# A change to a kernel

A Trainium2 kernel in raw Bass. Each change is traced through the code before it is run; then its result is given, and at the end why.

## The inputs

The reference program's inputs, by name, type and shape:

~~~text
L0_attn_hidden_states: float32 [1, 2048, 256]
L0_attn_in_proj_w: float32 [256, 8512]
L0_attn_conv_w: float32 [4352, 4]
L0_attn_conv_b: float32 [4352]
L0_attn_dt_bias: float32 [64]
L0_attn_A_log: float32 [64]
L0_attn_D_param: float32 [64]
L0_attn_norm_w: float32 [4096]
L0_attn_out_proj_w: float32 [4096, 256]
L0_ffn_lut: float32 [16]
L0_ffn_gate_idx: int32 [688, 256]
L0_ffn_up_idx: int32 [688, 256]
L0_ffn_down_idx: int32 [256, 688]
~~~

## The kernel

This version passes the check below. Parts that the changes do not touch are left out, as marked.

~~~python
from contextlib import ExitStack
import concourse.bass as bass
from concourse import mybir
F32 = mybir.dt.float32
F32R = mybir.dt.float32r
I32 = mybir.dt.int32
ALU = mybir.AluOpType
ACT = mybir.ActivationFunctionType
P = 128
L = 2048
D = 256
KT = D // P
INTER = 688
MT = -(-INTER // P)
LUT = 16
H, HP, N = 64, 64, 128
DI = H * HP
TT = 512
NT = L // TT
CH = P
NC = L // CH
CPT = TT // CH
PAIRS = H // 2
TAPS = 4
EPS = 1e-5
def split_matmul(nc, out, l_hi, l_lo, r_hi, r_lo, start, stop, skip=False):
    nc.tensor.matmul(out, l_hi, r_hi, start=start, stop=False, skip_group_check=skip)
    nc.tensor.matmul(out, l_hi, r_lo, start=False, stop=False, skip_group_check=skip)
    return nc.tensor.matmul(out, l_lo, r_hi, start=False, stop=stop, skip_group_check=skip)
# ... lines 30 to 35 stand in the diff
        self.sg, self.h, self.hi, self.lo = sg, h, hi, lo
        self.gate_done = sem(name + "_gate_done")
        self.up_done = sem(name + "_up_done")
        self.silu_done = sem(name + "_silu_done")
# ... lines 40 to 45 stand in the diff
        T, m = divmod(k, MT)
        if m == 0:
            pe.wait_ge(self.ready, KT * (T + 1))
        for what, b, done in (("gate", 2 * (k % 2), self.gate_done), ("up", 2 * (k % 2) + 1, self.up_done)):
            if what == "up" and m == MT - 1:
                break
            if k >= 2:
                pe.wait_ge(self.h_done, k - 1)
            for kt in range(KT):
                cols = slice(T * TT, (T + 1) * TT)
                last = split_matmul(self.nc, self.bank(b), self.w[what + "_hi"][:, kt, m * P:(m + 1) * P],
                                    self.w[what + "_lo"][:, kt, m * P:(m + 1) * P], self.xh[:, kt, cols],
                                    self.xl[:, kt, cols], start=(kt == 0), stop=(kt == KT - 1))
# ... lines 59 to 68 stand in the diff
                                start=(m == 0 and s % 2 == 0), stop=(m == MT - 1), skip=True)
        last.then_inc(self.down_done, 1)
    def scalar_silu(self, act, k):
        act.wait_ge(self.gate_done, k + 1)
        if k >= 2:
            act.wait_ge(self.h_done, k - 1)
        self.nc.scalar.activation(self.sg[:, k % 2, :], self.bank(2 * (k % 2)), ACT.Silu).then_inc(self.silu_done, 1)
    def scalar_hi(self, act, k):
# ... lines 77 to 84 stand in the diff
        self.nc.gpsimd.tensor_tensor(self.lo[:, k % 3, :], self.h[:, k % 2, :], self.hi[:, k % 3, :].bitcast(F32),
# ... lines 86 to 93 stand in the diff
            return
        dve.wait_ge(self.up_done, ups(k))
        self.nc.vector.tensor_tensor(self.h[:, k % 2, :], self.bank(2 * (k % 2) + 1), self.sg[:, k % 2, :],
                                     ALU.mult).then_inc(self.h_done, 1)
    def vector_add(self, dve, T):
        dve.wait_ge(self.down_done, MT * (T + 1))
        for b in range(2):
            rows = self.x[:, T * CPT + 2 * b:T * CPT + 2 * b + 2, :]
            last = self.nc.vector.scalar_tensor_tensor(rows, self.bank(4 + b).rearrange("p (s d) -> p s d", s=2), 0.5,
                                                       rows, ALU.mult, ALU.add)
        last.then_inc(self.x_done, 1)
class TileNorm:
    def __init__(self, nc, name, sem, sb, x, xn, xT_hi, xT_lo, banks, ident):
        self.nc, self.x, self.xn, self.hi, self.lo, self.banks, self.ident = nc, x, xn, xT_hi, xT_lo, banks, ident
# ... lines 108 to 113 left out
        self.step = sem(name + "_step")
        self.steps = 0
        self.var_ready = sem(name + "_var_ready")
        self.sd_ready = sem(name + "_sd_ready")
        self.normed = sem(name + "_normed")
        self.turned = sem(name + "_turned")
        self.hi_done = sem(name + "_hi_done")
        self.lo_done = sem(name + "_lo_done")
# ... lines 122 to 142 left out
    def vector_rstd(self, dve, n, first, last):
        nc, c = self.nc, slice(first, last)
# ... lines 145 to 155 left out
    def normalise_of(self, s):
        self.nc.vector.tensor_scalar(self.xn[:, s % CPT, :], self.x[:, s, :], self.mv[:, s, 0:1],
                                     self.rs[:, s:s + 1], ALU.subtract, ALU.mult).then_inc(self.normed, 1)
    def tensor_turn(self, pe, T, banks=None):
# ... lines 160 to 167 left out
    def scalar_hi(self, act, T, banks=None):
        banks = banks or self.banks
        act.wait_ge(self.turned, T + 1)
        for kt in range(KT):
            self.nc.scalar.activation(self.hi[:, kt, T * TT:(T + 1) * TT], banks[kt],
                                      ACT.Copy).then_inc(self.hi_done, 1)
    def vector_lo(self, dve, T, banks=None):
# ... lines 175 to 177 left out
    def lo_of(self, dve, T, kt, banks=None):
        banks = banks or self.banks
        dve.wait_ge(self.hi_done, KT * T + kt + 1)
        self.nc.vector.tensor_tensor(self.lo[:, kt, T * TT:(T + 1) * TT], banks[kt],
                                     self.hi[:, kt, T * TT:(T + 1) * TT].bitcast(F32),
                                     ALU.subtract).then_inc(self.lo_done, 1)
def macaron(nc, x, w_in, conv_w, conv_b, dt_bias, a_log, d_param, norm_w, w_out, lut, gate_idx, up_idx, down_idx, out):
# ... lines 185 to 189 left out
    sem = lambda name: ctx.enter_context(nc.semaphore(name))
# ... lines 191 to 193 left out
    x1_dram = nc.dram_tensor("x1_scratch", (P, NC, D), F32, kind="Internal").ap()
    cum_dram = nc.dram_tensor("cum_scratch", (H, L), F32, kind="Internal").ap()
    e_dram = nc.dram_tensor("e_scratch", (H, L), F32, kind="Internal").ap()
    ffn_w_shapes = {"gate": [P, KT, MT * P], "up": [P, KT, MT * P], "down": [P, MT, D]}
# ... lines 198 to 200 left out
    psum = ctx.enter_context(nc.psum_tensor("psum", [P, 8, TT], F32))
    bank = lambda b: psum[:, b, :]
# ... lines 203 to 215 left out
    idx = {"gate": sb("gate_idx_sb", [P, MT, D], I32), "up": sb("up_idx_sb", [P, MT, D], I32),
# ... lines 217 to 239 left out
    for n in ("down_hi", "down_lo"):
# ... lines 241 to 251 left out
    x3 = sbu("x_res3", [P, NC, D], F32)
# ... lines 253 to 257 left out
    picked = sbu("picked", [P, 2, MT * D], F32)
# ... lines 259 to 263 left out
    wo_raw = sb("wo_raw", [P, 2, D], F32)
# ... lines 265 to 268 left out
    wo_hi = sb("wo_hi", [P, GP, D], F32R)
    wo_lo = sb("wo_lo", [P, GP, D], F32R)
# ... lines 271 to 274 left out
    f_h = sb("ffn1_hidden", [P, 2, TT], F32)
    f_hi = sb("ffn1_hidden_hi", [P, 3, TT], F32R)
    f_lo = sb("ffn1_hidden_lo", [P, 3, TT], F32R)
    x_res = sb("x_res1", [P, NC, D], F32)
    xn = sb("xn1", [P, CPT, D], F32)
# ... lines 280 to 287 left out
    ln1 = TileNorm(nc, "ln1", sem, sb, x_res, xn, xT_hi, xT_lo, [bank(6), bank(7)], ident)
    ln2 = TileNorm(nc, "ln2", sem, sb, x_res, xn, xT_hi, xT_lo, [bank(6), bank(7)], ident)
# ... lines 290 to 296 left out
    ln3 = TileNorm(nc, "ln3", sem, sbs, x3, None, xT_hi, xT_lo, [bank(6), bank(7)], ident)
    small.close()
    sbu("small_tables", [P, TT], F32)
    xn3 = sbu("xn3", [P, CPT, D], F32)
# ... lines 301 to 303 left out
    ffn2 = TickFfn(nc, "ffn2", sem, bank, x3, xT_hi, xT_lo, ln3.lo_done, w3, f3_sg, f3_h, f3_hi, f3_lo)
# ... lines 305 to 310 left out
    xdt = sb("xdt", [P, 2, CPT, 2, HP], F32)
    xend = sb("xend", [P, CPT, 2, HP], F32)
    inner = sb("inner", [P, 2, CPT - 1, 2, HP], F32)
    carry = sb("carry", [P, 2, GP, 2, HP], F32)
# ... lines 315 to 322 left out
    names = ("lut_in pad_done const_done picked_done picked_used w_hi_done w_lo_done spilled "
             "gate_done up_done silu_done h_done f_hi_done f_lo_done down_done x_done x1_out "
# ... lines 325 to 328 left out
    (lut_in, pad_done, const_done, picked_done, picked_used, w_hi_done, w_lo_done, spilled,
     gate_done, up_done, silu_done, h_done, f_hi_done, f_lo_done, down_done, x_done, x1_out,
     w_small_in, w_small_hi, w_small_lo, w_dt_pad, vec_in, conv_in, chan_in, a_ready, cum_out,
     bc_proj, bc_evac, bc_step, bc_done, bc_ready, B_turned, B_tok_done, CB_psum, CB_done,
     dt_proj, zT_done, z_turned, dt_step, na_ready, ez_ready, ez1_ready, ln_ready, dA_ready, cum_psum, total_psum,
     cum_ready, end_ready, decays_done, cum_turned, cumT_done) = [sem(n) for n in names.split()]
    x_in = [sem(f"x_in{g}") for g in range(NT)]
    idx_in = {n: sem(n + "_idx_in") for n in ORDER}
    names = ("x_proj x_evac conv_step conv_done xs_done g_proj g_evac sg_done x_turned xdt_done xend_done "
             "states_done scan_step off_done off_scaled relu_done exp_done M_done diag_done v_done hid_done sq_done squares_done "
             "out_done mixed_done xw_hi_done xw_lo_done gw_hi_done gw_lo_done wo_done")
    (x_proj, x_evac, conv_step, conv_done, xs_done, g_proj, g_evac, sg_done, x_turned, xdt_done, xend_done,
     states_done, scan_step, off_done, off_scaled, relu_done, exp_done, M_done, diag_done, v_done, hid_done, sq_done, squares_done,
     out_done, mixed_done, xw_hi_done, xw_lo_done, gw_hi_done, gw_lo_done, wo_done) = [sem("loop_" + n) for n in names.split()]
    cum_in, xw_in, wo_in = [[sem(f"{n}{i}") for i in range(2)] for n in ("cum_in", "xw_in", "wo_in")]
    e_in, gw_in = [sem(f"e_in{i}") for i in range(2)], sem("gw_in")
    x1_in, w_back, wd_back, rows_out = sem("x1_in"), sem("w_back"), sem("wd_back"), sem("rows_out")
    sums_psum, rms_var, rms_sd_ready, rms_step = sem("sums_psum"), sem("rms_var"), sem("rms_sd_ready"), sem("rms_step")
# ... lines 347 to 352 stand in the diff
    DT_BANKS, Z_BANK = (3, 3, 2, 4), 3
    CUM_BANKS, TOTAL_BANKS, ROW_BANKS = (3, 7), (3, 6), ((3, 2), (6, 7))
    gate_bank = lambda k: 2 * k % 3
    up_bank = lambda k: (2 * k + 1) % 3
    AHEAD = 8
    G_TICKS = (4, 7)
    WO_TICKS = (5, 6, 12, 15)
    X_SLOTS = (5, 7, 7, 9)
    G_SLOTS = (6, 8)
    def dec_psum(n):
        return psum[:, dec_bank[n]:dec_bank[n] + 3, :].rearrange("p b c -> p (b c)")
    def beside(part):
        return w["gate" + part][:, :, (MT - 1) * P + HP:(MT - 1) * P + HP + TAIL]
    def up_tail(part):
        return w["up" + part][:, :, (MT - 1) * P:INTER].bitcast(F32)
    def tile(t):
        return slice(t * TT, (t + 1) * TT)
    def by_chunk(b):
        return bank(b).rearrange("p (c h) -> p c h", h=H)
    def batch(b):
        return slice(b * BC_CH, (b + 1) * BC_CH)
# ... lines 374 to 388 left out
    def rms_chunks(n):
        first, last = ((0, 1), (1, 3), (3, NT))[n]
        return slice(first * CPT, last * CPT)
# ... lines 392 to 397 left out
    def per_chunk_head(table, v):
        j, t = at_slot(v)
        p = pair_of(v)
        return table[:, t * CPT:(t + 1) * CPT, 2 * p:2 * p + 2].unsqueeze(3).to_broadcast([P, CPT, 2, HP])
# ... lines 402 to 406 left out
    with nc.Block() as block:
        @block.sync
        def _(sp):
# ... lines 410 to 437 left out
                    sp.wait_ge(xw_lo_done, p - 1)
                sp.dma_start(xw_raw[:, p % 2], w_in_t[:, :, col:col + P]).then_inc(xw_in[p % 2], 16)
            def load_g_weights(q):
                half = GP * P // 2
                if q >= 1:
                    sp.wait_ge(gw_lo_done, q)
                sp.dma_start(gw_raw[:], w_in_t[:, :, q * half:(q + 1) * half]).then_inc(gw_in, 16)
            def load_wo(p):
                if p >= 2:
                    sp.wait_ge(wo_lo_done, p - 1)
                sp.dma_start(wo_raw[:, p % 2], w_out[p * P:(p + 1) * P, :]).then_inc(wo_in[p % 2], 16)
            def spill(i):
                sp.wait_ge(w_hi_done, i + 1)
# ... lines 451 to 456 stand in the diff
                sp.wait_ge(x_done, T + 1)
                sp.dma_start(x1_dram[:, T * CPT:(T + 1) * CPT, :], x_res[:, T * CPT:(T + 1) * CPT, :]).then_inc(x1_out, 16)
            def store_rows(b):
                sp.wait_ge(cumT_done, BATCH * 2 * (b + 1))
                for i in range(BATCH):
                    sp.dma_start(cum_dram[:, tile(b * BATCH + i)], zT[0:H, i, :]).then_inc(cum_out, 16)
                    sp.dma_start(e_dram[:, tile(b * BATCH + i)], eT[0:H, i, :]).then_inc(cum_out, 16)
            def rows_stored(v):
                return 16 * 2 * BATCH * (at_slot(v)[1] // BATCH + 1)
            def load_cum(v):
                head = 2 * pair_of(v)
                if v == 0:
                    sp.wait_ge(down_done, FFN_TICKS)
# ... lines 470 to 477 left out
            def load_e(v):
                head = 2 * pair_of(v)
                sp.wait_ge(off_scaled, nth(v - 2))
                for h in range(2):
                    sp.dma_start(e_row[h * HP:(h + 1) * HP, v % 2, :],
                                 e_dram[head + h:head + h + 1, tile(at_slot(v)[1])].partition_broadcast(HP)
# ... lines 484 to 508 left out
            for s in range(-8, ALL):
# ... lines 510 to 529 left out
                if s < 0 or g == GROUPS - 1:
                    continue
# ... lines 532 to 546 left out
            for part in ("down_hi", "down_lo"):
                sp.dma_start(w3[part][:].bitcast(F32), w_dram[part]).then_inc(wd_back, 16)
            for T in range(NT):
                sp.wait_ge(ffn2.x_done, T + 1)
                sp.dma_start(out_rows[:, T * CPT:(T + 1) * CPT, :],
                             x3[:, T * CPT:(T + 1) * CPT, :]).then_inc(rows_out, 16)
            sp.wait_ge(rows_out, 16 * NT)
        @block.scalar
        def _(act):
            def weights_hi(i):
                act.wait_ge(picked_used, (i + 1) * LUT)
                nc.scalar.activation(w[ORDER[i] + "_hi"][:].rearrange("p a b -> p (a b)"), dec_psum(ORDER[i]),
                                     ACT.Copy).then_inc(w_hi_done, 1)
            def ffn_hi(k):
# ... lines 561 to 567 stand in the diff
                    act.wait_ge(h_done, k - 1)
                nc.scalar.activation(f_sg[:, k % 2, :], bank(gate_bank(k)), ACT.Silu).then_inc(silu_done, 1)
            def split_x_hi(p):
                act.wait_ge(xw_in[p % 2], (p // 2 + 1) * 16)
                act.wait_ge(picked_used, len(ORDER) * LUT)
                j = p % GP
                nc.scalar.activation(xw_hi[:, :, j * P:(j + 1) * P], xw_raw[:, p % 2], ACT.Copy).then_inc(xw_hi_done, 1)
            def split_g_hi(q):
                cols = slice(q % 2 * 2 * P, (q % 2 + 1) * 2 * P)
                act.wait_ge(gw_in, (q + 1) * 16)
                act.wait_ge(picked_used, len(ORDER) * LUT)
                nc.scalar.activation(gw_hi[:, :, cols], gw_raw[:], ACT.Copy).then_inc(gw_hi_done, 1)
            def scale_wo(p):
                act.wait_ge(wo_in[p % 2], (p // 2 + 1) * 16)
                act.wait_ge(chan_in, 64)
                act.wait_ge(w_small_lo, 2)
                nc.scalar.activation(wo_raw[:, p % 2, :], wo_raw[:, p % 2, :], ACT.Copy,
                                     scale=norm_sb[:, p:p + 1]).then_inc(wo_done, 1)
                act.wait_ge(wo_done, p + 1)
                nc.scalar.activation(wo_hi[:, p % GP, :], wo_raw[:, p % 2, :], ACT.Copy).then_inc(wo_hi_done, 1)
            def evac_bc(T, banks):
                for bc in range(2):
# ... lines 590 to 595 left out
                    nc.scalar.activation(to, bank(banks[bc]), ACT.Identity, bias=bias_bc[:, bc:bc + 1],
# ... lines 597 to 602 left out
            def evac_B_tok(T, b):
                act.wait_ge(B_turned, T + 1)
                nc.scalar.activation(B_tok[:, T * CPT:(T + 1) * CPT, :], bank(b).rearrange("p (c n) -> p c n", n=N),
                                     ACT.Copy).then_inc(B_tok_done, 1)
# ... lines 607 to 624 left out
            def rows(b):
                for i in range(BATCH):
                    act.wait_ge(cum_turned, b * BATCH + i + 1)
                    nc.scalar.activation(zT[0:H, i, :], psum[0:H, ROW_BANKS[b][i], :], ACT.Copy).then_inc(cumT_done, 1)
# ... lines 629 to 643 left out
            def after_hi(k):
                if k < GP:
                    split_x_hi(k)
                elif k in G_TICKS:
                    split_g_hi(G_TICKS.index(k))
                elif k in WO_TICKS:
# ... lines 650 to 666 left out
                if k == 23:
                    silu_bc(2)
                    rows(0)
# ... lines 670 to 705 left out
            def evac_g(v, how=ACT.Copy):
                act.wait_ge(g_proj, nth(v))
                act.wait_ge(hid_done, nth(v - 8))
                nc.scalar.activation(sg[:, v % 8, :], bank(G_BANK), how).then_inc(g_evac, 1)
# ... lines 710 to 728 left out
            def evac_x(v):
                act.wait_ge(x_proj, nth(v))
                act.wait_ge(v_done, nth(v - 7))
                nc.scalar.activation(xs[:, v % 7, :], bank(X_BANK + v % 2), ACT.Identity,
# ... lines 733 to 742 left out
            nc.scalar.activation(w_bc_hi[:], w_bc_raw[:], ACT.Copy).then_inc(w_small_hi, 1)
            nc.scalar.activation(w_dt_hi[:, :, 0:H], w_dt_raw[:], ACT.Copy).then_inc(w_small_hi, 1)
# ... lines 745 to 749 left out
            nc.scalar.activation(beside("_hi"), up_tail("_hi"), ACT.Copy).then_inc(tail_done, 1)
            weights_hi(2)
            for k in range(FFN_TICKS):
# ... lines 753 to 759 left out
            for s in range(-8, ALL):
                if s < -5:
                    fill(s)
                    continue
                if s == 0:
                    rows(1)
# ... lines 766 to 772 left out
                elif alive(s + 3) and not early:
                    relus(s + 3)
                if alive(s + 8):
                    evac_g(s + 8, ACT.Silu if phase else ACT.Copy)
# ... lines 777 to 799 left out
                if s == ALL - 2:
                    ln3.scalar_hi(act, 0, [bank(b) for b in turn_banks(0)])
# ... lines 802 to 805 left out
            for k in range(FFN_TICKS):
                if k >= 1:
                    ffn2.scalar_hi(act, k - 1)
                ffn2.scalar_silu(act, k)
# ... lines 810 to 816 left out
            ffn2.scalar_hi(act, FFN_TICKS - 1)
        @block.gpsimd
        def _(pool):
            nc.gpsimd.memset(idx["gate"][:, MT - 1, :], -1).then_inc(pad_done, 1)
            nc.gpsimd.memset(idx["up"][:, MT - 1, :], -1).then_inc(pad_done, 1)
            nc.gpsimd.memset(idx["down"][:, :, INTER:], -1).then_inc(pad_done, 1)
            nc.gpsimd.memset(ident[:], 0.0).then_inc(const_done, 1)
            nc.gpsimd.memset(upper[:], 1.0).then_inc(const_done, 1)
            nc.gpsimd.memset(ones[:], 1.0).then_inc(const_done, 1)
            pool.wait_ge(const_done, 3)
            nc.gpsimd.affine_select(out=ident[:], in_=ident[:], compare_op=ALU.not_equal, fill=1.0, base=0,
                                    pattern=[[-1, P]], channel_multiplier=1).then_inc(const_done, 1)
            nc.gpsimd.affine_select(out=upper[:], in_=upper[:], compare_op=ALU.is_ge, fill=0.0, base=0,
                                    pattern=[[1, P]], channel_multiplier=-1).then_inc(const_done, 1)
            nc.gpsimd.memset(w_dt_hi[:].bitcast(F32), 0.0)
            nc.gpsimd.memset(w_dt_lo[:].bitcast(F32), 0.0).then_inc(w_dt_pad, 1)
            pool.wait_ge(w_small_hi, 2)
            pool.wait_ge(w_dt_pad, 1)
            nc.gpsimd.tensor_tensor(w_bc_lo[:], w_bc_raw[:], w_bc_hi[:].bitcast(F32), ALU.subtract).then_inc(w_small_lo, 1)
# ... lines 836 to 841 stand in the diff
                nc.gpsimd.tensor_tensor(f_lo[:, k % 3, :], f_h[:, k % 2, :], f_hi[:, k % 3, :].bitcast(F32),
                                        ALU.subtract).then_inc(f_lo_done, 1)
            def split_x_lo(p):
                j = p % GP
                pool.wait_ge(xw_hi_done, p + 1)
                nc.gpsimd.tensor_tensor(xw_lo[:, :, j * P:(j + 1) * P], xw_raw[:, p % 2],
                                        xw_hi[:, :, j * P:(j + 1) * P].bitcast(F32), ALU.subtract).then_inc(xw_lo_done, 1)
            def split_g_lo(q):
                cols = slice(q % 2 * 2 * P, (q % 2 + 1) * 2 * P)
                pool.wait_ge(gw_hi_done, q + 1)
                nc.gpsimd.tensor_tensor(gw_lo[:, :, cols], gw_raw[:], gw_hi[:, :, cols].bitcast(F32),
                                        ALU.subtract).then_inc(gw_lo_done, 1)
            def sum_halos(v):
                t, pairs, n = v // GP % NT, slice(pair_of(v), pair_of(v) + GP), sums_before(v)
# ... lines 856 to 870 left out
            def split_wo_lo(p):
# ... lines 872 to 874 left out
                nc.gpsimd.tensor_tensor(wo_lo[:, p % GP, :], wo_raw[:, p % 2, :], wo_hi[:, p % GP, :].bitcast(F32),
                                        ALU.subtract).then_inc(wo_lo_done, 1)
            def split_hid(v):
# ... lines 878 to 884 left out
                nc.gpsimd.tensor_tensor(hid_lo[:], hid[:, v % 2, :], hid_hi[:, v % 2, :].bitcast(F32),
                                        ALU.subtract).then_inc(hid_lo_done, 1)
            def split_x(p):
                cols = slice(p % GP * P, (p % GP + 1) * P)
# ... lines 889 to 892 left out
            def split_g(q):
                cols = slice(q % 2 * 2 * P, (q % 2 + 1) * 2 * P)
# ... lines 895 to 898 left out
            def split_wo(p):
                pool.wait_ge(wo_in[p % 2], (p // 2 + 1) * 16)
                nc.gpsimd.tensor_tensor(wo_raw[:, p % 2, :], wo_raw[:, p % 2, :], norm_sb[:, p:p + 1].to_broadcast([P, D]),
# ... lines 902 to 925 left out
            for k in range(1, FFN_TICKS + 1):
# ... lines 927 to 929 left out
                elif k - 1 in G_TICKS:
                    split_g_lo(G_TICKS.index(k - 1))
                elif k - 1 in WO_TICKS:
# ... lines 933 to 935 left out
            for s in range(-8, ALL):
# ... lines 937 to 950 left out
                if s < 0 or g == GROUPS - 1:
                    continue
# ... lines 953 to 959 left out
            for k in range(FFN_TICKS):
                ffn2.pool_lo(pool, k)
        @block.vector
        def _(dve):
# ... lines 964 to 969 left out
                    dve.wait_ge(picked_used, step - 1)
                nc.vector.tensor_scalar(picked[:, step % 2, :], idx[n][:].rearrange("p a b -> p (a b)"), float(k),
                                        lut_sb[:, k:k + 1], ALU.is_equal, ALU.mult).then_inc(picked_done, 1)
            def weights_lo(i, third):
                n = ORDER[i]
                dve.wait_ge(w_hi_done, i + 1)
                c = slice(third * TT, (third + 1) * TT)
                nc.vector.tensor_tensor(w[n + "_lo"][:].rearrange("p a b -> p (a b)")[:, c], dec_psum(n)[:, c],
                                        w[n + "_hi"][:].rearrange("p a b -> p (a b)").bitcast(F32)[:, c],
                                        ALU.subtract).then_inc(w_lo_done, 1)
            def stats1(s):
                if s % CPT == 0:
                    dve.wait_ge(x_in[s // CPT], 16)
# ... lines 983 to 996 stand in the diff
                    rows = x_res[:, T * CPT + 2 * b:T * CPT + 2 * b + 2, :]
                    last = nc.vector.scalar_tensor_tensor(rows, bank(4 + b).rearrange("p (s d) -> p s d", s=2), 0.5, rows,
                                                          ALU.mult, ALU.add)
                last.then_inc(x_done, 1)
            def spread_d():
                dve.wait_ge(chan_in, 64)
                heads = d_rows[:].rearrange("p (k two) -> p k two", two=2)
                for half in range(2):
                    rows = slice(half * HP, (half + 1) * HP)
                    nc.vector.tensor_copy(d_sb[rows, :], heads[rows, :, half]).then_inc(d_done, 1)
            def stats2(T):
                dve.wait_ge(x_done, T + 1)
                ln2.vector_stats(T)
# ... lines 1010 to 1013 left out
            def taps_bc(T, bc, b):
                at = conv_B[:, T % 2, :] if bc == 0 else CT[:, tile(T)]
                dve.wait_ge(bc_evac, 2 * T + bc + 1)
                for step in range(TAPS - 1):
# ... lines 1018 to 1021 left out
                    elif T > 0:
# ... lines 1023 to 1031 left out
            def mask_CB(T, b):
                dve.wait_ge(CB_psum, T + 1)
                nc.vector.tensor_tensor(CB[:, T * CPT:(T + 1) * CPT, :], bank(b).rearrange("p (c i) -> p c i", i=CH),
# ... lines 1035 to 1047 left out
            def dt_plus_one(b):
# ... lines 1049 to 1051 left out
                chain(nc.vector.scalar_tensor_tensor(ez[:], ez1[:], -1.0, ez[:], ALU.add, ALU.subtract))
                chain(nc.vector.tensor_tensor(zmax[:], zmax[:], ez[:], ALU.subtract))
# ... lines 1054 to 1063 left out
            def to_end_arg(b):
                dve.wait_ge(cum_ready, b + 1)
                dve.wait_ge(total_psum, b + 1)
                nc.vector.tensor_tensor(zmax[:], by_chunk(TOTAL_BANKS[b]), CUM[:, batch(b), :],
                                        ALU.subtract).then_inc(end_ready, 1)
            def before_mult(k):
                if k == 18:
                    dt_plus_one(0)
                if k == 19:
                    dt_sum(0)
                if k == 20:
                    copy_cum(0)
                if k == 21:
                    to_end_arg(0)
            def after_mult(k):
                for T in range(NT - 1):
                    b = MT * (T + 1)
                    if k == b + 1:
                        ffn_add(T)
                        stats2(T)
                    if k == b + 2:
# ... lines 1085 to 1090 stand in the diff
                    taps_bc(0, 0, 6)
                    taps_bc(0, 1, 7)
                if k == 12:
                    mask_CB(0, 7)
                if k == 16:
                    taps_bc(1, 0, 6)
                    taps_bc(1, 1, 7)
                if k == 17:
                    dt_arg(0)
                if k == 18:
                    mask_CB(1, 7)
# ... lines 1102 to 1107 stand in the diff
                    ffn_add(NT - 1)
                    stats2(NT - 1)
                    mask_CB(2, 7)
                    normalise2(NT - 1)
                if s == -7:
                    ln2.vector_lo(dve, NT - 1)
                if s == -5:
                    taps_bc(3, 0, 6)
                if s == -4:
                    dt_arg(1)
                    taps_bc(3, 1, 7)
                if s == -3:
                    dt_plus_one(1)
# ... lines 1121 to 1141 left out
            def times_dt(v):
# ... lines 1143 to 1147 left out
                nc.vector.tensor_tensor(xdt[:, v % 2], psum[:, XT_BANK, :].rearrange("p (c h q) -> p c h q", h=2, q=HP),
                                        per_chunk_head(DT, v), ALU.mult).then_inc(xdt_done, 1)
            def to_chunk_end(v):
# ... lines 1151 to 1154 left out
                nc.vector.tensor_tensor(xend[:, 0:n], psum[:, XT_BANK, 0:n * P].rearrange("p (c h q) -> p c h q", h=2, q=HP),
# ... lines 1156 to 1163 left out
            def scan(v, c):
# ... lines 1165 to 1177 left out
                for h in range(2):
# ... lines 1179 to 1184 left out
                    nc.vector.scalar_tensor_tensor(after, before, scalar_of(CHUNK_DECAY, v, chunk, h),
                                                   psum[:, ST_BANK, c * P + h * HP:c * P + (h + 1) * HP],
                                                   ALU.mult, ALU.add).then_inc(scan_step, 1)
            def scale_off(v):
                dve.wait_ge(off_done, nth(v))
                dve.wait_ge(e_in[v % 2], (v // 2 + 1) * 32)
                cols = slice(CH if at_slot(v)[1] == 0 else 0, TT)
                nc.vector.tensor_tensor(psum[:, Y_BANK, cols], psum[:, Y_BANK, cols], e_row[:, v % 2, cols],
                                        ALU.mult).then_inc(off_scaled, 1)
            def skip_path(v):
# ... lines 1195 to 1199 left out
                nc.vector.scalar_tensor_tensor(hid[:, v % 2, :], xs[:, v % 7, :], d_sb[:, p:p + 1], bank(Y_BANK),
# ... lines 1201 to 1217 left out
            def rms_variance(n):
# ... lines 1219 to 1222 left out
                nc.vector.tensor_scalar(rms_ve[:, c], bank(G_BANK)[:, c], 1.0 / DI, EPS, ALU.mult,
# ... lines 1224 to 1232 left out
            def second_residual(T):
                dve.wait_ge(x1_in, 16)
                dve.wait_ge(mixed_turned, T + 1)
                for s in range(T * CPT, (T + 1) * CPT):
                    half = psum[:, mixed_banks(T)[s % CPT // 2], s % 2 * D:(s % 2 + 1) * D]
# ... lines 1238 to 1251 left out
            for i in range(len(ORDER)):
                for k in range(LUT):
# ... lines 1254 to 1262 left out
                    if i == 1 and 6 <= k < 6 + CPT:
                        ln1.normalise_of(k - 6)
                    if i == 1 and 10 <= k < 13:
                        weights_lo(0, k - 10)
                    if i == 1 and 13 <= k < 13 + KT:
                        ln1.lo_of(dve, 0, k - 13)
                    if i == 2 and k in (2, 4, 6):
                        weights_lo(1, k // 2 - 1)
                    if (i, k) == (2, 8):
                        dve.wait_ge(w_lo_done, 6)
                        nc.vector.tensor_copy(beside("_lo"), up_tail("_lo")).then_inc(tail_done, 1)
            for third in range(3):
                weights_lo(2, third)
# ... lines 1276 to 1281 stand in the diff
                    ln1.vector_lo(dve, (k + 1) // 2)
                after_mult(k)
            dve.wait_ge(d_done, 2)
            for s in range(-8, ALL):
                if s == -3:
                    dve.wait_ge(x1_out, 16 * NT)
                    dve.wait_ge(ln2.normed, NC)
                    dve.wait_ge(ln2.turned, NT)
                if alive(s + 7):
                    conv_tap(s + 7, 0)
                if alive(s + 2):
                    scan(s + 2, 0)
                if alive(s + 7):
                    conv_tap(s + 7, 1)
# ... lines 1296 to 1314 left out
                    to_end_arg(1)
                if alive(s + 2):
                    masked(s + 2)
                    scale_off(s + 2)
                if s == ALL - 6:
                    second_residual(0)
                if s == ALL - 4:
                    third_norm(0)
                    rms_variance(1)
                if s == ALL - 3:
                    ln3.vector_lo(dve, 0, [bank(b) for b in turn_banks(0)])
                if s >= 0 and s % GP == GP - 1 and s < ALL - 1:
                    add_out(s)
                prep(s)
# ... lines 1329 to 1334 stand in the diff
                    rms_variance(2)
                if k % MT == 1 and k > MT:
                    ffn2.vector_add(dve, k // MT - 1)
                if k == 1 or k >= MT and k % MT == 0 and T < NT:
                    second_residual(T)
                if k == MT + 1:
                    rms_scale(2)
                if k % MT == 2 and T < NT:
# ... lines 1343 to 1348 stand in the diff
            def decode(i, k):
                n = ORDER[i]
                if n == "down" and k == 0:
                    pe.wait_ge(w_lo_done, 3)
                rows, cols = idx[n].shape[1], idx[n].shape[2] // P
                step = i * LUT + k
                pe.wait_ge(picked_done, step + 1)
                for c in range(cols):
                    for r in range(rows):
                        block_at = c * rows + r
                        src = picked[:, step % 2, (r * cols + c) * P:(r * cols + c + 1) * P]
                        last = nc.tensor.matmul(dec_psum(n)[:, block_at * P:(block_at + 1) * P], src, ident[:],
                                                start=(k == 0 and block_at % 4 == 0), stop=(k == LUT - 1),
                                                is_transpose=True, skip_group_check=True)
                last.then_inc(picked_used, 1)
            def turn1(T):
                pe.wait_ge(ln1.lo_done, KT * T)
                ln1.tensor_turn(pe, T)
            def ffn_in(k):
                T, m = divmod(k, MT)
                if k == 0:
                    pe.wait_ge(w_lo_done, 6)
                    pe.wait_ge(tail_done, 2)
                if m == 0:
                    pe.wait_ge(ln1.lo_done, KT * (T + 1))
                for what, b, done in (("gate", gate_bank(k), gate_done), ("up", up_bank(k), up_done)):
                    if what == "up" and m == MT - 1:
                        break
                    if what == "gate" and k >= 2:
                        pe.wait_ge(h_done, k - 1)
                    if what == "up" and k >= 1:
                        pe.wait_ge(silu_done if m > 0 else h_done, k)
                    for kt in range(KT):
                        last = split_matmul(nc, bank(b), w[what + "_hi"][:, kt, m * P:(m + 1) * P],
                                            w[what + "_lo"][:, kt, m * P:(m + 1) * P], xT_hi[:, kt, tile(T)],
                                            xT_lo[:, kt, tile(T)], start=(kt == 0), stop=(kt == KT - 1))
# ... lines 1385 to 1396 stand in the diff
                                        start=(m == 0 and s % 2 == 0), stop=(m == MT - 1), skip=True)
                last.then_inc(down_done, 1)
            def proj_bc(T, banks):
                if T == 0:
                    pe.wait_ge(w_small_lo, 2)
                pe.wait_ge(ln2.lo_done, KT * (T + 1))
                for bc in range(2):
                    for kt in range(KT):
                        last = split_matmul(nc, bank(banks[bc]), w_bc_hi[:, kt, bc * N:(bc + 1) * N],
                                            w_bc_lo[:, kt, bc * N:(bc + 1) * N], xT_hi[:, kt, tile(T)],
                                            xT_lo[:, kt, tile(T)], start=(kt == 0), stop=(kt == KT - 1))
                    last.then_inc(bc_proj, 1)
            def turn_B(T, b):
                pe.wait_ge(bc_ready, 2 * T + 1)
                for c in range(CPT):
                    last = nc.tensor.transpose(bank(b)[:, c * N:(c + 1) * N], conv_B[:, T % 2, c * CH:(c + 1) * CH], ident[:])
                last.then_inc(B_turned, 1)
            def make_CB(T, b):
                pe.wait_ge(bc_ready, 2 * T + 2)
                for c in range(CPT):
                    tok = (T * CPT + c) * CH
                    last = nc.tensor.matmul(bank(b)[:, c * CH:(c + 1) * CH], conv_B[:, T % 2, c * CH:(c + 1) * CH],
                                            CT[:, tok:tok + CH], start=True, stop=True)
                last.then_inc(CB_psum, 1)
            def proj_dt(T):
                pe.wait_ge(ln2.lo_done, KT * (T + 1))
                for kt in range(KT):
                    last = split_matmul(nc, bank(DT_BANKS[T]), w_dt_hi[:, kt, :], w_dt_lo[:, kt, :], xT_hi[:, kt, tile(T)],
                                        xT_lo[:, kt, tile(T)], start=(kt == 0), stop=(kt == KT - 1))
                last.then_inc(dt_proj, 1)
            def turn_z(b):
                pe.wait_ge(zT_done, BATCH * (b + 1))
                for c in range(BC_CH):
                    last = nc.tensor.transpose(bank(Z_BANK)[:, c * H:(c + 1) * H],
                                               zT[0:H, c // CPT, (c % CPT) * CH:(c % CPT + 1) * CH], ident[0:H, 0:H])
                last.then_inc(z_turned, 1)
            def cum_sums(b):
                pe.wait_ge(dA_ready, b + 1)
                nc.tensor.matmul(bank(CUM_BANKS[b]), upper[:], ez[:].rearrange("p c h -> p (c h)"),
                                 start=True, stop=True).then_inc(cum_psum, 1)
            def totals(b):
                if CUM_BANKS[b] == TOTAL_BANKS[b]:
                    pe.wait_ge(cum_ready, b + 1)
                nc.tensor.matmul(bank(TOTAL_BANKS[b]), ones[:], ez[:].rearrange("p c h -> p (c h)"),
# ... lines 1441 to 1471 left out
                if k == 21:
                    pe.wait_ge(B_tok_done, 2)
                    pe.wait_ge(CB_done, 2)
                    ln2.tensor_turn(pe, 2)
                if k == 22:
                    proj_bc(2, (6, 7))
            def after_down(k):
                if k == 19:
                    cum_sums(0)
                if k == 20:
                    totals(0)
                if k == 23:
                    pe.wait_ge(h_done, FFN_TICKS - 1)
# ... lines 1485 to 1493 stand in the diff
                    proj_x(1)
                    pe.wait_ge(B_tok_done, 3)
                    pe.wait_ge(CB_done, 3)
                    ln2.tensor_turn(pe, NT - 1)
                    proj_g(1)
                if s == -6:
                    pe.wait_ge(cumT_done, 2 * BATCH)
                    proj_dt(2)
                    proj_x(2)
                    proj_dt(3)
                    proj_bc(3, (6, 7))
                    proj_g(2)
            def proj(v, to, hi, lo, done):
                j, t = at_slot(v)
                for kt in range(KT):
                    last = split_matmul(nc, to, hi[:, kt, j * P:(j + 1) * P],
# ... lines 1510 to 1512 left out
            def proj_x(v):
                pe.wait_ge(xw_lo_done, pair_of(v) + 1)
                pe.wait_ge(conv_done, nth(v - 2))
                if v < SLOTS:
                    pe.wait_ge(ln2.lo_done, KT * (at_slot(v)[1] + 1))
                proj(v, bank(X_BANK + v % 2), xw_hi, xw_lo, x_proj)
            def proj_g(v):
                pe.wait_ge(gw_lo_done, pair_of(v) // 2 + 1)
                pe.wait_ge(g_evac, nth(v - 1))
                if v < SLOTS:
                    pe.wait_ge(ln2.lo_done, KT * (at_slot(v)[1] + 1))
                proj(v, bank(G_BANK), gw_hi, gw_lo, g_proj)
# ... lines 1525 to 1541 left out
            def off(v):
# ... lines 1543 to 1546 left out
                for c in range(first, CPT):
                    before = inner[:, v % 2, c - 1] if c > 0 else carry[:, t % 2, j]
                    tok = (t * CPT + c) * CH
                    last = nc.tensor.matmul(psum[:, Y_BANK, c * CH:(c + 1) * CH],
                                            before.rearrange("p h q -> p (h q)"), CT[:, tok:tok + CH],
                                            start=(c == first), stop=False, skip_group_check=True)
                last.then_inc(off_done, 1)
            def diag(v):
                pe.wait_ge(M_done, nth(v))
                pe.wait_ge(off_scaled, nth(v))
                for c in range(CPT):
                    for h in range(2):
                        last = nc.tensor.matmul(psum[h * HP:(h + 1) * HP, Y_BANK, c * CH:(c + 1) * CH],
                                                xdt[:, v % 2, c, h, :], M[:, v % 3, h, c * CH:(c + 1) * CH],
                                                start=False, stop=True, skip_group_check=True)
                last.then_inc(diag_done, 1)
            def out_proj(v):
# ... lines 1564 to 1571 left out
                for m in range(KT):
                    cols = slice(m * P, (m + 1) * P)
# ... lines 1574 to 1576 left out
            def sum_squares(t):
# ... lines 1578 to 1580 left out
                for c in range(t * CPT, (t + 1) * CPT):
                    last = nc.tensor.matmul(bank(G_BANK)[:, c:c + 1], squares[:, c * CH:(c + 1) * CH], ones[:, 0:1],
                                            start=True, stop=True)
                last.then_inc(sums_psum, 1)
            def turn_mixed(T):
# ... lines 1586 to 1588 left out
                else:
                    pe.wait_ge(mixed_done, KT * (ALL // GP))
                    if T > 1:
                        pe.wait_ge(ln3.lo_done, KT * T)
                for s in range(T * CPT, (T + 1) * CPT):
                    for m in range(KT):
                        at = s % 2 * D + m * P
# ... lines 1596 to 1604 left out
            for k in range(FFN_TICKS):
# ... lines 1606 to 1612 left out
            ffn_down(FFN_TICKS - 2)
            ffn_down(FFN_TICKS - 1)
            for s in range(-8, ALL):
                if s < -5:
                    fill(s)
                    continue
# ... lines 1619 to 1635 left out
                if alive(s + 8):
                    proj_x(s + 8)
# ... lines 1638 to 1640 left out
                if s == ALL - 2:
                    pe.wait_ge(w_back, 16 * 4)
                    ffn2.tensor_in(pe, 0)
# ... lines 1644 to 1647 left out
                if s == ALL - 3:
                    ln3.tensor_turn(pe, 0, [bank(b) for b in turn_banks(0)])
# ... lines 1650 to 1657 left out
            for k in range(FFN_TICKS):
                if k > 0:
                    ffn2.tensor_in(pe, k)
# ... lines 1661 to 1668 left out
                if k >= 2:
                    ffn2.tensor_down(pe, k - 2)
            ffn2.tensor_down(pe, FFN_TICKS - 2)
            ffn2.tensor_down(pe, FFN_TICKS - 1)
# ... lines 1673 to 1680 left out
def kernel(**inputs):
# ... lines 1682 to 1690 left out
    out = nc.dram_tensor("out_dram", (1, L, D), F32, kind="ExternalOutput").ap()
# ... lines 1692 to 1694 left out
~~~

## The check

Each version is built for the chip and then run in the instruction-level simulator with its race detector on. The run must end, and the outputs must be finite and agree with the reference within bounds. A version can fail by a data race, a semaphore race, a deadlock, NaN or inf, wrong values, a read of memory that it has not written, or a refusal by the build. The simulator fills memory that was never written with NaN and refuses most reads of bytes that still belong to an earlier tile.

## Change 1, to the kernel above

~~~diff
--- before.py
+++ after.py
@@ -30,6 +30,9 @@
 TAIL = INTER - (MT - 1) * P
 def ups(k):
     return k + 1 - (k + 1) // MT
+def stacked_matmul(nc, out, both, w_hi, w_lo):
+    nc.tensor.matmul(out, both, w_hi, start=False, stop=False, skip_group_check=True)
+    return nc.tensor.matmul(out, both, w_lo, start=False, stop=True, skip_group_check=True)
 class TickFfn:
     def __init__(self, nc, name, sem, bank, x, xT_hi, xT_lo, ready, w, sg, h, hi, lo):
         self.nc, self.bank, self.x, self.xh, self.xl, self.ready, self.w = nc, bank, x, xT_hi, xT_lo, ready, w
@@ -40,6 +43,7 @@
         self.h_done = sem(name + "_h_done")
         self.hi_done = sem(name + "_hi_done")
         self.lo_done = sem(name + "_lo_done")
+        self.tail_lo_done = sem(name + "_tail_lo_done")
         self.down_done = sem(name + "_down_done")
         self.x_done = sem(name + "_x_done")
     def tensor_in(self, pe, k):
@@ -59,10 +63,18 @@
             last.then_inc(done, 1)
     def tensor_down(self, pe, k):
         T, m = divmod(k, MT)
-        pe.wait_ge(self.lo_done, k + 1)
+        if m == MT - 1:
+            pe.wait_ge(self.tail_lo_done, T + 1)
+        else:
+            pe.wait_ge(self.lo_done, ups(k))
         if m == 0 and T > 0:
             pe.wait_ge(self.x_done, T)
         for s in range(CPT):
+            if m == MT - 1:
+                last = stacked_matmul(self.nc, self.bank(4 + s // 2)[:, (s % 2) * D:(s % 2 + 1) * D],
+                                      self.hi[:, k % 3, s * P:(s + 1) * P],
+                                      self.w["down_hi"][:, m, :], self.w["down_lo"][:, m, :])
+                continue
             last = split_matmul(self.nc, self.bank(4 + s // 2)[:, (s % 2) * D:(s % 2 + 1) * D],
                                 self.hi[:, k % 3, s * P:(s + 1) * P], self.lo[:, k % 3, s * P:(s + 1) * P],
                                 self.w["down_hi"][:, m, :], self.w["down_lo"][:, m, :],
@@ -77,8 +89,15 @@
         act.wait_ge(self.h_done, k + 1)
         if k >= 3:
             act.wait_ge(self.down_done, k - 2)
-        self.nc.scalar.activation(self.hi[:, k % 3, :], self.h[:, k % 2, :], ACT.Copy).then_inc(self.hi_done, 1)
+        rows = slice(0, HP if k % MT == MT - 1 else P)
+        self.nc.scalar.activation(self.hi[rows, k % 3, :], self.h[rows, k % 2, :], ACT.Copy).then_inc(self.hi_done, 1)
+    def vector_tail_lo(self, dve, k):
+        dve.wait_ge(self.hi_done, k + 1)
+        self.nc.vector.tensor_tensor(self.hi[HP:P, k % 3, :], self.h[0:HP, k % 2, :],
+                                     self.hi[0:HP, k % 3, :].bitcast(F32), ALU.subtract).then_inc(self.tail_lo_done, 1)
     def pool_lo(self, pool, k):
+        if k % MT == MT - 1:
+            return
         pool.wait_ge(self.hi_done, k + 1)
         if k >= 3:
             pool.wait_ge(self.down_done, k - 2)
@@ -86,8 +105,8 @@
                                      ALU.subtract).then_inc(self.lo_done, 1)
     def vector_mult(self, dve, k):
         dve.wait_ge(self.silu_done, k + 1)
-        if k >= 2:
-            dve.wait_ge(self.lo_done, k - 1)
+        if k >= 2 and (k - 2) % MT < MT - 1:
+            dve.wait_ge(self.lo_done, ups(k - 2))
         if k % MT == MT - 1:
             self.nc.vector.tensor_tensor(self.h[0:HP, k % 2, :], self.bank(2 * (k % 2))[HP:P], self.sg[0:HP, k % 2, :],
                                          ALU.mult).then_inc(self.h_done, 1)
@@ -347,6 +366,7 @@
     mixed_turned, x2_done = sem("mixed_turned"), sem("x2_done")
     halo_in, halo_step, halo_done = sem("halo_in"), sem("halo_step"), sem("halo_done")
     folded, d_done, tail_done = sem("folded"), sem("d_done"), sem("tail_done")
+    doubled, tail_lo_done = sem("doubled"), sem("tail_lo_done")
     wo_hi_done, wo_lo_done, hid_hi_done, hid_lo_done = [sem(n) for n in ("wo_hi_done", "wo_lo_done", "hid_hi_done", "hid_lo_done")]
     dec_bank = {"gate": 3, "up": 0, "down": 3}
     FFN_TICKS = NT * MT
@@ -451,6 +471,8 @@
                 sp.wait_ge(w_lo_done, 3 * (i + 1))
                 if i == 0:
                     sp.wait_ge(tail_done, 2)
+                if i == 2:
+                    sp.wait_ge(doubled, 1)
                 for part in ("_hi", "_lo"):
                     sp.dma_start(w_dram[ORDER[i] + part], w[ORDER[i] + part][:].bitcast(F32)).then_inc(spilled, 16)
             def store_x1(T):
@@ -561,7 +583,8 @@
                 act.wait_ge(h_done, k + 1)
                 if k >= 3:
                     act.wait_ge(down_done, k - 2)
-                nc.scalar.activation(f_hi[:, k % 3, :], f_h[:, k % 2, :], ACT.Copy).then_inc(f_hi_done, 1)
+                rows = slice(0, HP if k % MT == MT - 1 else P)
+                nc.scalar.activation(f_hi[rows, k % 3, :], f_h[rows, k % 2, :], ACT.Copy).then_inc(f_hi_done, 1)
             def ffn_silu(k):
                 act.wait_ge(gate_done, k + 1)
                 if k >= 2:
@@ -836,6 +859,8 @@
             nc.gpsimd.tensor_tensor(w_dt_lo[:, :, 0:H], w_dt_raw[:], w_dt_hi[:, :, 0:H].bitcast(F32),
                                     ALU.subtract).then_inc(w_small_lo, 1)
             def ffn_lo(k):
+                if k % MT == MT - 1:
+                    return
                 pool.wait_ge(f_hi_done, k + 1)
                 if k >= 3:
                     pool.wait_ge(down_done, k - 2)
@@ -983,14 +1008,18 @@
                 ln1.stats_of(s)
             def ffn_mult(k):
                 dve.wait_ge(silu_done, k + 1)
-                if k >= 2:
-                    dve.wait_ge(f_lo_done, k - 1)
+                if k >= 2 and (k - 2) % MT < MT - 1:
+                    dve.wait_ge(f_lo_done, ups(k - 2))
                 if k % MT == MT - 1:
                     nc.vector.tensor_tensor(f_h[0:HP, k % 2, :], bank(gate_bank(k))[HP:P], f_sg[0:HP, k % 2, :],
                                             ALU.mult).then_inc(h_done, 1)
                     return
                 dve.wait_ge(up_done, ups(k))
                 nc.vector.tensor_tensor(f_h[:, k % 2, :], bank(up_bank(k)), f_sg[:, k % 2, :], ALU.mult).then_inc(h_done, 1)
+            def ffn_tail_lo(k):
+                dve.wait_ge(f_hi_done, k + 1)
+                nc.vector.tensor_tensor(f_hi[HP:P, k % 3, :], f_h[0:HP, k % 2, :], f_hi[0:HP, k % 3, :].bitcast(F32),
+                                        ALU.subtract).then_inc(tail_lo_done, 1)
             def ffn_add(T):
                 dve.wait_ge(down_done, MT * (T + 1))
                 for b in range(2):
@@ -1085,6 +1114,10 @@
                         normalise2(T)
                     if k == b + 3:
                         ln2.vector_lo(dve, T)
+                if k == 2:
+                    dve.wait_ge(w_lo_done, 9)
+                    nc.vector.tensor_copy(w["down_hi"][HP:P, MT - 1, :],
+                                          w["down_hi"][0:HP, MT - 1, :].bitcast(F32)).then_inc(doubled, 1)
                 if k == 6:
                     spread_d()
                 if k == 10:
@@ -1102,6 +1135,7 @@
                 if k == 22:
                     taps_bc(2, 0, 6)
                 if k == 23:
+                    ffn_tail_lo(k)
                     taps_bc(2, 1, 7)
             def prep(s):
                 if s == -8:
@@ -1276,6 +1310,8 @@
             for k in range(FFN_TICKS):
                 before_mult(k)
                 ffn_mult(k)
+                if k % MT == 0 and k > 0:
+                    ffn_tail_lo(k - 1)
                 if k in (0, 2, 4):
                     ln1.vector_normalise(dve, k // 2 + 1)
                 if k in (1, 3, 5):
@@ -1329,6 +1365,8 @@
             rms_scale(1)
             for k in range(FFN_TICKS):
                 ffn2.vector_mult(dve, k)
+                if k % MT == 0 and k > 0:
+                    ffn2.vector_tail_lo(dve, k - 1)
                 T = k // MT + 1
                 if k == 0:
                     add_out(ALL - 1)
@@ -1343,6 +1381,7 @@
                     third_norm(T)
                 if k % MT == 4 and T < NT:
                     ln3.vector_lo(dve, T)
+            ffn2.vector_tail_lo(dve, FFN_TICKS - 1)
             ffn2.vector_add(dve, NT - 1)
         @block.tensor
         def _(pe):
@@ -1385,12 +1424,22 @@
                     last.then_inc(done, 1)
             def ffn_down(k):
                 T, m = divmod(k, MT)
-                pe.wait_ge(f_lo_done, k + 1)
+                if m == MT - 1:
+                    pe.wait_ge(tail_lo_done, T + 1)
+                else:
+                    pe.wait_ge(f_lo_done, ups(k))
                 if k == 0:
                     pe.wait_ge(w_lo_done, 9)
                 if m == 0 and T > 0:
                     pe.wait_ge(x_done, T)
+                if k == MT - 1:
+                    pe.wait_ge(doubled, 1)
                 for s in range(CPT):
+                    if m == MT - 1:
+                        last = stacked_matmul(nc, bank(4 + s // 2)[:, (s % 2) * D:(s % 2 + 1) * D],
+                                              f_hi[:, k % 3, s * P:(s + 1) * P], w["down_hi"][:, m, :],
+                                              w["down_lo"][:, m, :])
+                        continue
                     last = split_matmul(nc, bank(4 + s // 2)[:, (s % 2) * D:(s % 2 + 1) * D],
                                         f_hi[:, k % 3, s * P:(s + 1) * P], f_lo[:, k % 3, s * P:(s + 1) * P],
                                         w["down_hi"][:, m, :], w["down_lo"][:, m, :],
@@ -1485,9 +1534,9 @@
                     turn_cum(0)
             def fill(s):
                 if s == -8:
+                    proj_x(0)
                     turn_B(2, 6)
                     make_CB(2, 7)
-                    proj_x(0)
                     pe.wait_ge(x_done, NT)
                     proj_g(0)
                 if s == -7:
~~~

### Trace

1. Hunks in order.
 - New `stacked_matmul`: two accumulating matmuls, `start=False`, left operand `both`.
 - `TickFfn`: new `tail_lo_done`. `tensor_down` waits and stacks at m = 5; `scalar_hi` writes rows 0:64 at the tail. New `vector_tail_lo` writes `hi[HP:P]`. `pool_lo` skips tails and `vector_mult` has a new wait.
 - Semaphores `doubled`, `tail_lo_done`.
 - `spill(2)` waits `doubled`.
 - Ffn1 copies of the above: `ffn_hi`, `ffn_lo`, `ffn_mult`, `ffn_tail_lo`.
 - `after_mult(2)` copies `down_hi` rows 0:64 of block 5 to rows 64:128. `after_mult(23)` gets `ffn_tail_lo(23)`.
 - The DVE loops call the tail step at k = 6, 12, 18; ffn2 calls its last one after the loop.
 - `ffn_down` has new waits and stacking.
 - `fill(-8)`: `proj_x(0)` moves to the front.

2. Arithmetic. MT = 6, TAIL = 48, HP = 64. Tail gate columns 0:48 hold gate, 64:112 hold up. The tail mult reads `bank(gate_bank(k))[HP:P]` and writes `f_h[0:HP]`; 64 rows suffice. The left operand holds hi in rows 0:64 and lo in 64:128. Against doubled `down_hi` it yields hi·w_hi + lo·w_hi. Against `down_lo` it yields hi·w_lo plus lo times rows 64:128 of `down_lo`. Are those rows zero? `memset(idx["down"][:, :, INTER:], -1)` makes rows 48:128 of block 5 match no k, so hi and psum are 0, and `weights_lo` gives 0. The doubling waits `w_lo_done` 9, after that subtraction. The three products of `split_matmul` are preserved.

3. Accumulation. The flag `start=(m == 0 and s % 2 == 0)` clears each of banks 4 and 5 once per T; m = 5 previously never started. The stacked pair adds with `start=False`, the last has `stop=True`, and `skip_group_check=True` is set. The bits set at m = 0 make both matmuls accumulate, as the Trainium skill's PSUM page describes.

4. Operands. The tail subtract reads `f_h[0:HP]` and `f_hi[0:HP]`, both SBUF inputs from quadrant 0, and writes partition 64. The skill's Vector page restricts two SBUF inputs to one quadrant; these share it. A differing output start only affects holding. The output is F32R, as `f_lo` was, so the rounding is the same. The doubling copies already rounded values as F32 into F32R. 64 partitions from 64 fit. The pair reads `[P, 128]` and `[P, 256]`, inside a half bank.

5. Does the `f_hi` slot race? Tails k = 5, 11, 17, 23 all use slot 2. At k = 5, act waits `down_done` 3 (`ffn_down(2)`, the slot's last reader), then raises `f_hi_done` to 6; DVE waits `f_hi_done` k + 1 = 6, so its write follows that reader. Next writer: act at k = 8 waits `down_done` 6, raised by `ffn_down(5)`, which waited `tail_lo_done` 1. Both sides are ordered. The other rows of `f_hi` belong to act alone, and 0:64 against 64:128 are disjoint.

6. `f_h` reuse. `ups` of 0, 4, 5, 6 is 1, 5, 5, 6, and the Pool engine increments `f_lo_done` once per non-tail tick. mult(6) waits `ups(4)` = 5: correct. mult(7): k − 2 = 5 is a tail, so there is no wait; are act's and DVE's reads of `f_h` slot 1 done? `ffn_tail_lo(5)` ran on DVE at k = 6 and waited `f_hi_done` 6, so act's read finished. DVE's own read precedes mult(7) on a strict FIFO queue, with the wait `dve.wait_ge(silu_done, k + 1)` between. mult(8) waits `ups(6)` = 6, the sixth Pool increment, tick 6. Last: mult(23) waits `ups(21)` = 22 − 3 = 19; ticks 0..21 minus 3 tails give 19.

7. PE waits. `ffn_down(6)` waits `f_lo_done` 6 and `ffn_down(22)` waits `ups(22)` = 23 − 3 = 20, the Pool total. The tail waits 1, 2, 3, 4. `tail_lo_done` totals 3 from the loop and 1 from `after_mult(23)`; each wait can be met. Any wait in a left-out line on `f_lo_done` above 20 could not be met; none is printed.

8. Cycle at k = 6? DVE: mult(6) needs silu(6) and up(6). PE `ffn_in(6)` needs `h_done` 5 for gate and 6 for up, both earlier. The tail step then needs act's `ffn_hi(5)`, which needs `h_done` 6 and `down_done` 3. PE's `ffn_down(5)` comes after `ffn_down(4)` and waits for the tail step. `ffn_add(0)` at k = 7 follows on DVE and waits `down_done` 6. No circle in the printed lines.

9. End of ffn1. `ffn_tail_lo(23)` now stands ahead of `taps_bc(2, 1, 7)`. Does act run `ffn_hi(23)` without those taps? `silu_bc(2)` stands under `if k == 23`; printed `after_hi` is named for running after the hi copy, but the act loop body is left out. With hi first, there is no cycle. `ffn_hi(23)` otherwise waits `h_done` 24, which is mult(23), ahead on DVE, and `down_done` 21.

10. Doubling and readers. Writer DVE at k = 2; readers of block 5: `ffn_down(5)` after `doubled` 1, and later ones after it on PE; the spill after `doubled` 1. `ffn_down(0..4)` touch other blocks. Act's write of `down_hi` precedes `weights_lo(2)` by `w_hi_done` 3. The spill carries the doubled rows to `w3`, so ffn2's `down_hi` is doubled too.

11. Could SP's stall on `doubled` starve something DVE needs by k = 2? `split_x_hi(0)` and (1) wait for loads on SP; the order of `spill(2)` against those loads is left out. A load of p ≥ 2 waits `xw_lo_done`, and act's `after_hi(2)` comes with tick 2's copy, which needs mult(2), just ahead of the doubling. This place stays unproven either way and cannot carry a failure verdict.

12. Ffn2. `vector_tail_lo(5)` follows mult(6), act does `scalar_hi(5)` before `scalar_silu(6)`, and `tensor_down(5)` comes at k = 7 ahead of `vector_add(0)`. The last tail step precedes `vector_add(3)`, whose `down_done` 24 needs it. Slots as in step 5. `tail_lo_done` totals 4.

13. `fill(-8)`: `proj_x(0)` no longer sits behind `bc_ready` 5 and 6. What did those waits protect? `proj_x` has its own waits: `xw_lo_done` 1, `conv_done`, `ln2.lo_done`. The number of `X_BANK` is left out. The ffn banks 0, 1, 2 were last read by mult(22), silu(23) and mult(23). PE's preceding `ffn_down(23)` waits `tail_lo_done` 4, which follows mult(23) and `f_hi_done` 24 (hence silu(23)). So those ffn readers are closed. The turned rows in bank 2 are read by `rows(0)`, printed after `silu_bc(2)`, so the old position is not shown to order that read either.

14. Weighing. No printed line breaks. The riskiest new access is DVE's write of `f_hi[HP:P]` beside act's writes and PE's reads of that slot; `dve.wait_ge(f_hi_done, k + 1)` and `pe.wait_ge(tail_lo_done, T + 1)` close it. The residual risk is a hang through the left-out SP or act order. A pass is expected.

Verdict before the run: it passes the check (chance of passing: 77 in 100).

### Result

The version failed with a data race.

~~~text
RaceCondition: Single-core race (core 0)
WRITE(ffn1_hidden) without proper synchronization with prior op READ(ffn1_hidden) which is DVE instruction #129, but this WRITE is only synchronized with DVE instructions through #128.
Prior Instruction I-7186 : DVE TensorTensor wait:S[f_hi_done]>=6 out=[dt.float32r@ffn1_hidden_hi_set+99328:[[1536, 64], [1, 512]]] in=[dt.float32@ffn1_hidden_set+512:[[1024, 64], [1, 512]], dt.float32@ffn1_hidden_hi_set+1024:[[1536, 64], [1, 512]]] op=AluOpType.subtract  update:S[tail_lo_done]++1
Current Instruction I-7192 : DVE TensorTensor wait:S[up_done]>=7 out=[dt.float32@ffn1_hidden_set+512:[[1024, 128], [1, 512]]] in=[dt.float32@psum_set:[[4096, 128], [1, 512]], dt.float32@ffn1_silu_gate_set+512:[[1024, 128], [1, 512]]] op=AluOpType.mult  update:S[h_done]++1
~~~

## Trying a fix

The prior instruction is `ffn_tail_lo(5)`: it waits `f_hi_done` 6 and reads rows 0:64 of `f_h` slot 1. The current one is `ffn_mult(7)`: it waits `up_done` 7, which is `ups(7)`, and overwrites slot 1. The new condition `if k >= 2 and (k - 2) % MT < MT - 1:` gives tick 7 no wait on the slot's previous reader. Step 6 relied on queue order instead, but that does not complete a read in time, and `silu_done` 8 does not cover it. The repair must make mult(k) wait for the tail subtract of k - 2, whose count is `(k - 2) // MT + 1`: 1, 2, 3 at ticks 7, 13, 19. The wait belongs at the overwriting mult, since tick 6 uses slot 0. `vector_mult` in `TickFfn` has the same slip.

~~~diff
--- before.py
+++ after.py
@@ -108,4 +108,6 @@
         if k >= 2 and (k - 2) % MT < MT - 1:
             dve.wait_ge(self.lo_done, ups(k - 2))
+        elif k >= 2:
+            dve.wait_ge(self.tail_lo_done, (k - 2) // MT + 1)
         if k % MT == MT - 1:
             self.nc.vector.tensor_tensor(self.h[0:HP, k % 2, :], self.bank(2 * (k % 2))[HP:P], self.sg[0:HP, k % 2, :],
@@ -1011,4 +1013,6 @@
                 if k >= 2 and (k - 2) % MT < MT - 1:
                     dve.wait_ge(f_lo_done, ups(k - 2))
+                elif k >= 2:
+                    dve.wait_ge(tail_lo_done, (k - 2) // MT + 1)
                 if k % MT == MT - 1:
                     nc.vector.tensor_tensor(f_h[0:HP, k % 2, :], bank(gate_bank(k))[HP:P], f_sg[0:HP, k % 2, :],
~~~

Each awaited subtract stands earlier on DVE, after mult 6, 12 or 18, so the new waits 1, 2 and 3 are reachable and add no circle. They also carry act's read through `f_hi_done`. The last tail, 23, has no later mult; its reader reaches DVE again through `down_done` 24. The remaining risk is a hidden second fault: the moved `proj_x(0)`, whose bank is not printed, or SP's order around `doubled`. A pass is likely. Chance of passing: 83 in 100.

The patched version passed the check.

The run confirms that the check accepts the patched version, which was not run on a chip. Each new wait names the subtract that last read the slot, so the missing synchronization is supplied, and nothing of the change is given up. By the model under "On a chip" below, that order held on a chip already, so there the patch should change no result. The cause's "does not complete a read in time" says too much: the message shows only that the detector does not count queue order. The ffn2 hunk was not tested alone, so it is not proven.

## Why change 1 failed

The rule that decides the case comes from the message: for the race detector, the queue order of these two DVE instructions does not count as synchronization.

In the passing kernel Pool did this read, and `dve.wait_ge(f_lo_done, k - 1)` with value 6 ordered it before the write. The change moved the read to DVE and dropped that wait.

On a chip only the checker should object (not run). By the Trainium skill's Vector engine model, an instruction whose output starts in another quadrant than the last output to that memory is held until earlier Vector instructions finish. The tail writes from partition 64 and mult(7) from partition 0, so mult(7), or an instruction between, is held.

The trace in hindsight. Step 6 went wrong. It found the right pair and the missing wait, then closed it with "DVE's own read precedes mult(7) on a strict FIFO queue, with the wait `dve.wait_ge(silu_done, k + 1)` between". That took issue order as completion. It also assumed, without tracing, that `silu_done` 8 implies the tail subtract is done.

The subtract increments only `tail_lo_done`. In the printed code of the failing version that semaphore is awaited only by `ffn_down` at m = 5, and no printed wait puts `ffn_down(5)` before silu(7): `gate` needs `h_done` 6 and `up` needs `silu_done` 7. The order of `ffn_in(7)` and `ffn_down(5)` on PE is in left-out lines; the message shows that no chain through them reached mult(7). Listing the waiters on `tail_lo_done` would have shown it.

Step 12 let the same gap in ffn2's `h` pass with "Slots as in step 5", which concerned `hi` only. Step 14 then wrote "No printed line breaks", which is false for mult(7), and named the `hi` write as the riskiest access; the `h` rewrite was. Step 4's remark that the differing output start "only affects holding" was the fact that bears on the chip, left unused.

Step 13's list of last ffn readers is also wrong for bank 2: `gate_bank(22)` is 2, so silu(22) read it last, and mult(23) read bank 1. Its conclusion stands, since mult(23) waits for `silu_done` 24, which counts silu(22) too.

To carry over. When a buffer's reader moves to the engine that later rewrites the buffer and the old cross-engine wait is dropped, check that a wait, directly or through a traced chain, or an explicit drain puts the rewrite behind the new reader's completion. Queue order alone did not satisfy the race detector here.
